# A change to a kernel

A Trainium2 kernel in raw Bass. Each change is traced through the code before it is run; then its result is given, and at the end why.

## The inputs

From the reference program:

~~~python
kernel_name = 'mk_cond_resid_d4_seqx_r4_c012d0'
~~~

The reference program's inputs, by name, type and shape:

~~~text
x: float32 [64, 64, 512]
itok_B_0_15: int32 [64]
itok_B_0_6: int32 [64]
itok_Bx257_0_4111: int32 [64, 257]
itok_B_37_3939: int32 [64]
itok_B_0_7: int32 [64]
fside_8xS_0: float32 [8, 64]
L0_cond_W: float32 [16, 512, 512]
L0_cond_b: float32 [16, 512]
L1_cond_W: float32 [512, 512]
L1_cond_A: float32 [8, 16, 512]
L1_cond_Bm: float32 [8, 512, 16]
L1_cond_scalings: float32 [8]
L2_cond_Wq: float32 [512, 512]
L2_cond_Wk: float32 [256, 512]
L2_cond_Wv: float32 [256, 512]
L2_cond_Wo: float32 [512, 512]
L2_cond_q_norm_scale: float32 [64]
L2_cond_k_norm_scale: float32 [64]
L2_cond_k_blocks: float32 [4112, 4, 16, 64]
L2_cond_v_blocks: float32 [4112, 4, 16, 64]
L3_cond_weights: float32 [8, 64, 64]
~~~

## The kernel

This version passes the check below. Parts that the changes do not touch are left out, as marked.

~~~python
import concourse.bass as bass
from concourse import mybir
from contextlib import ExitStack
F32 = mybir.dt.float32
F32R = mybir.dt.float32r
I32 = mybir.dt.int32
ALU = mybir.AluOpType
ACT = mybir.ActivationFunctionType
AX = mybir.AxisListType
NB, T, D = 64, 64, 512
P = 128
DC = D // P
NP = NB // 2
NE, NA, RANK, NS = 16, 8, 16, 8
H, G, HD = 8, 4, 64
GP = G // 2
BLK, NSLOT, NBLK = 16, 257, 4112
WIN = 256
NK = WIN + T
KVD = 2 * G * HD
WSLOT = (WIN + T) // BLK + 1
WHALF = (WSLOT + 1) // 2
NWIN = 254
RUNS = T // BLK + 1
NRUN = NB * RUNS
REAL_COLS = (0, 12, 12 + RUNS * BLK, 12 + RUNS * BLK + NRUN, 13 + RUNS * BLK + NRUN)
REALS = REAL_COLS[4] + 2 * HD
PREP_STEP = NP - 22
MERGE_PARTS = 4
ROW_STEP = NP - 5
EPS = 1e-6
NONE = 60000
BIG = float(2.0 ** 100)
NEGLEN = WIN + WSLOT * BLK
BITS = 9
PAIR = 2
ROWLEN = NK + 2 ** BITS
KV_SLOTS = 8
KV_AHEAD = 2
KV_EARLY = 4
PACE = 3
PV_INCS = 1
WARM, WARM_X, WARM_T, WARM_Q, WARM_KEYS = 9, 6, 6, 24, 26
OWN = P
BANK = 512
# ... lines 46 to 50 left out
def build(nc, a):
    ctx = ExitStack()
    with ctx:
        def sb(name, shape, dt=F32, scope=ctx):
            return scope.enter_context(nc.sbuf_tensor(name, shape, dt))
        def sem(name):
            return ctx.enter_context(nc.semaphore(name))
        old_pairs = a["kvrows"].rearrange("(q r) n -> q (r n)", r=PAIR)
        new_rows = nc.dram_tensor("new_rows", (NB * T, KVD), F32).ap()
        x2_dram = nc.dram_tensor("x2_dram", (NP, P, D), F32).ap()
        q_dram = nc.dram_tensor("q_dram", (NB, P, GP * P), F32).ap()
        writer = nc.dram_tensor("writer", (NBLK, BLK), I32).ap()
        tok_dram = nc.dram_tensor("tok_dram", (NB, RUNS * BLK), F32).ap()
        blk_dram = nc.dram_tensor("blk_dram", (NB, RUNS), F32).ap()
        ident = sb("ident", [P, P])
        iota = sb("iota", [P, WIN])
        gains = sb("gains", [P, 2, 4, 32])
        reals = sb("reals", [P, REALS])
        fcols, mrow, run_row, scaling = (reals[:, c0:c1] for c0, c1 in zip(REAL_COLS, REAL_COLS[1:]))
        gain_in = reals[:, REAL_COLS[4]:].rearrange("p (w d) -> p w d", w=2)
        numbers = sb("numbers", [P, 1 + 2 * NB], I32)
        own_len, kvl_row, ad_row = numbers[:, 0:1], numbers[:, 1:1 + NB], numbers[:, 1 + NB:]
# ... lines 73 to 97 left out
        rows = [sb(f"rows{i}", [P, ROWLEN]) for i in range(2)]
# ... lines 99 to 140 left out
        row_sum = sb("row_sum", [P, 2, G])
        recip = sb("recip", [P, 2, G])
        pt = sb("pt", [P, 2, 2, 2, P])
        pt2 = sb("pt2", [P, 2, P])
        ot_hi, ot_lo = (sb(n, [P, 2, DC, P], F32R) for n in ("ot_hi", "ot_lo"))
        x2_in, x3, x4 = x_in, bias_in, x1
        bd = sb("bd", [P, 2, P])
        sbias = sb("sbias", [P, 2, 1])
        banks = ctx.enter_context(nc.psum_tensor("banks", [P, 8 * BANK], F32))
        ps = [banks[:, BANK * i:BANK * (i + 1)] for i in range(8)]
        ps_l0, ps_t2, ps_t3, ps_t1, ps_q, ps_kv, ps_la, ps_l1 = ps
        ps_s = [banks[:, n:n + NK] for n in S0]
        ps_kt, ps_pt, ps_pt2, ps_x = ps[3], ps[4:6], ps[6][:, 0:GP * P], ps[7]
        ps_o = ps[6][:, GP * P:2 * GP * P]
        ps_last, ps_mix = ps[0:2], ps[2:4]
        ld_ids, ld_small, ld_ident, ld_la, ld_w1, ld_lb, ld_wq, ld_wkv, ld_late, ld_wo = (sem(n) for n in (
            "ld_ids", "ld_small", "ld_ident", "ld_la", "ld_w1", "ld_lb", "ld_wq", "ld_wkv", "ld_late", "ld_wo"))
        cols_i, win_idx_ready, win_loaded = sem("cols_i"), sem("win_idx_ready"), sem("win_loaded")
        dv = sem("dv")
        pool_set, gains_ready = sem("pool_set"), sem("gains_ready")
        runs_stored, runs_loaded, none_stored = sem("runs_stored"), sem("runs_loaded"), sem("none_stored")
# ... lines 162 to 167 left out
        l0_done, t1_done, la_done, h_done = sem("l0_done"), sem("t1_done"), sem("la_done"), sem("h_done")
        t2_done, qkv_done, t3_done = sem("t2_done"), sem("qkv_done"), sem("t3_done")
# ... lines 170 to 182 left out
        ld_pair = [sem(f"ld_pair{i}") for i in range(2)]
        g_old = [sem(f"g_old{i}") for i in range(KV_SLOTS)]
        g_new = [sem(f"g_new{i}") for i in range(KV_SLOTS)]
        s_shared, s_done, kt_done, pt_done, pv_done = sem("s_shared"), sem("s_done"), sem("kt_done"), sem("pt_done"), sem("pv_done")
        wo_done, l3_done = sem("wo_done"), sem("l3_done")
        ld_mask = sem("ld_mask")
        mask_ready, sm_ready, recip_ready = sem("mask_ready"), sem("sm_ready"), sem("recip_ready")
        pt0_ready, pt1_ready, pt2_ready, ot_ready = sem("pt0_ready"), sem("pt1_ready"), sem("pt2_ready"), sem("ot_ready")
        x3_ready, x4_ready = sem("x3_ready"), sem("x4_ready")
        e_ready, kt_ready, prob_ready = sem("e_ready"), sem("kt_ready"), sem("prob_ready")
        st_out = [sem(f"st_out{i}") for i in range(2)]
        SMALL_DMAS = 2
        IN_DMAS = 5
        TOK_PARTS = 4
        PAIR_DMAS = 5
        def loop(eng, step, slots, first, end, last):
            for n in range(first):
                step(n, n // slots, n % slots)
            with eng.Fori(first // slots, last // slots) as j:
                for s in range(slots):
                    step(j * slots + s, j, s)
            for n in range(last, end):
                step(n, n // slots, n % slots)
        COLUMN_PARTS, WHOLE = ((0, D // 2), (D // 2, D)), ((0, D),)
        def is_last(pair):
            return isinstance(pair, int) and pair == NP - 1
        def on(n, lag, count):
            return not isinstance(n, int) or 0 <= n - lag < count
        def wait(eng, semaphore, value):
            if not isinstance(value, int) or value > 0:
                eng.wait_ge(semaphore, value)
        waits_passed = {"pool": sem("pool_waits_passed"), "dve": sem("dve_waits_passed")}
        def wait_alone(eng, name, semaphore, value):
            wait(eng, semaphore, value)
            if not isinstance(value, int):
                eng.sem_inc(waits_passed[name], 1)
        block = ctx.enter_context(nc.Block())
        @block.sync
        def _(sp):
# ... lines 222 to 302 left out
            sp.dma_start(wo_stage, a["wo"]).then_inc(ld_wo, 16)
            for k in range(NP, NP + 4):
                phase_one(k, k // 2, k % 2)
            for s in range(2):
                sp.wait_ge(st_q[s], (NP // 2 - s) * 16)
                sp.wait_ge(st_x2[s], NP // 2 * 16)
            sp.wait_ge(pool_set, 3)
            for s in range(2):
                sp.dma_start(mask[:, s, 0:T], a["own"]).then_inc(ld_mask, 16)
                sp.dma_start(mask[:, s, NK:], a["own"]).then_inc(ld_mask, 16)
            def load_queries(b, s):
                wait(sp, s_done, b * G - 3 * G if not isinstance(b, int) or b >= 4 else 0)
                if isinstance(b, int) and b == NB - 2:
                    sp.wait_ge(st_q[1], NP // 2 * 16)
                sp.dma_start(q_in[:, s, :, :].rearrange("p g m -> p (g m)"),
                             q_dram[bass.ds(b, 1)].rearrange("o p n -> (o p) n")).then_inc(ld_q[s], 16)
            for b in range(2):
                load_queries(b, b)
            def phase_two(b, j, s):
                if on(b, -2, NB):
                    load_queries(b + 2, (s + 2) % 4)
                if s % 2 == 0 and on(b, 6, NB):
                    k, t = (b // 2 if isinstance(b, int) else j * 2 + s // 2) - 3, 1 - s // 2
                    for i, (n0, n1) in enumerate(COLUMN_PARTS if is_last(k) else WHOLE):
                        sp.wait_ge(x4_ready, k + 1 + i)
                        sp.dma_start(a["out"][bass.ds(k, 1), :, n0:n1].rearrange("o p d -> (o p) d"), x4[:, t, n0:n1]).then_inc(st_out[t], 16)
                if s % 2 == 0 and on(b, 2, NB):
                    k, t = (b // 2 if isinstance(b, int) else j * 2 + s // 2) - 1, 1 - s // 2
                    wait(sp, x4_ready, k - 1)
                    sp.dma_start(x2_in[:, t, :], x2_dram[bass.ds(k, 1)].rearrange("o p d -> (o p) d")).then_inc(ld_pair[t], 16)
                    for h in range(2):
                        u = sp.value_load(ids_sb[0:1, 1, bass.ds(k * 2 + h, 1)], min_val=0, max_val=NS - 1)
                        sp.dma_start(bd[T * h:T * h + T, t, T * h:T * h + T],
                                     a["w3"][bass.ds(u, 1)].rearrange("o c d -> (o c) d")).then_inc(ld_pair[t], 16)
                        sp.dma_start(sbias[T * h:T * h + T, t, :],
                                     a["b3"][bass.ds(u, 1)].rearrange("o d n -> (o d) n")).then_inc(ld_pair[t], 16)
            loop(sp, phase_two, 4, 8, NB + 6, NB - 4)
            for t in range(2):
                sp.wait_ge(st_out[t], (NP // 2 + (len(COLUMN_PARTS) - 1 if t == (NP - 1) % 2 else 0)) * 16)
                sp.wait_ge(st_kv[t], NP // 2 * 16)
            sp.wait_ge(writer_stored, 48)
            sp.wait_ge(none_stored, 16)
        @block.gpsimd
        def _(pool):
            nc.gpsimd.memset(none_i[:, :], NONE).then_inc(pool_set, 1)
            nc.gpsimd.memset(neg_half[:, :], -0.5).then_inc(pool_set, 1)
            pool.wait_ge(win_idx_ready, 1)
            for w in range(2):
                pool.indirect_dma_start(out=win_i[:, w, :], out_offset=None, in_=a["windows"],
                                        in_offset=bass.IndirectOffsetOnAxis(ap=icol[:, 4 + w:5 + w], axis=0)).then_inc(win_loaded, 16)
            def store_writers():
                pool.wait_ge(none_stored, 16)
                pool.wait_ge(merged_ready, 1)
                for m in range(3):
                    n = P if m < 2 else NB
                    pool.indirect_dma_start(out=writer, out_offset=bass.IndirectOffsetOnAxis(ap=wr_idx[0:n, m:m + 1], axis=0),
                                            in_=merged_i[0:n, m, :], in_offset=None,
                                            bounds_check=NBLK - 1, oob_is_err=False).then_inc(writer_stored, 16)
            def load_writers(w0, w1):
                pool.wait_ge(writer_stored, 48)
                pool.wait_ge(cols_i, 1)
                for w in range(w0, min(w1, WHALF)):
                    pool.indirect_dma_start(out=table_i[:, w, :], out_offset=None, in_=writer,
                                            in_offset=bass.IndirectOffsetOnAxis(ap=win_both[:, w:w + 1], axis=0)).then_inc(
                                                table_loaded, 16)
            def sum_x_bias(k, j, s):
                pool.wait_ge(ld_in[s], IN_DMAS * 16 * (j + 1) - (2 * 16 if isinstance(s, int) and s == 0 else 0))
                nc.gpsimd.tensor_tensor(xb[:, s, :], x_in[:, s, :], bias_in[:, s, :], ALU.add).then_inc(xb_ready, 1)
            SIDE = {PREP_STEP + 3 * MERGE_PARTS: store_writers}
# ... lines 372 to 403 left out
            def gather_old(b):
                s = b % KV_SLOTS
                if b >= KV_SLOTS:
                    pool.wait_ge(pv_done, PV_INCS * (b - KV_SLOTS + 1))
                if s == ROT0 // (3 * KVD) and b < KV_SLOTS:
                    pool.wait_ge(q_last, 1)
                n = b - KV_AHEAD - PACE + 1
                if n >= 0:
                    pool.wait_ge(s_done, G * n + 2)
                pool.indirect_dma_start(out=kv[:, s, 0:PAIR, :].rearrange("p c n -> p (c n)"), out_offset=None, in_=old_pairs,
                                        in_offset=bass.IndirectOffsetOnAxis(ap=idx[:, b, 0:1], axis=0)).then_inc(g_old[s], 16)
            def gather_first():
                pool.wait_ge(idx_ready, 1)
                pool.wait_ge(l0_done, NP)
                for b in range(KV_EARLY):
                    gather_old(b)
            SIDE[NP - 1] = gather_first
            loop(pool, phase_one, 2, 4, NP + 1, PREP_STEP)
            def last_pow(g0, g1, count):
                t = (NP - 1) % 2
                pool.wait_ge(ss_ready, count)
                nc.gpsimd.tensor_tensor(rms[:, t, g0:g1], ss[:, t, g0:g1], neg_half[:, g0:g1], ALU.pow).then_inc(rms_ready, 1)
            last_pow(8, 12, NP)
            pool.wait_ge(h_done, NP)
            pool.wait_ge(qkv_done, NP)
            nc.gpsimd.memset(bd[:, :, :], 0.0).then_inc(pool_set, 1)
            last_pow(0, 8, NP + 1)
            pool.wait_ge(rot_ready, NP - 1)
            pool.wait_ge(tab_ready, NP)
            def gather_new(b):
                s = b % KV_SLOTS
                n = b - PACE
# ... lines 436 to 439 left out
                pool.indirect_dma_start(out=kv[0:OWN, s, 2, :], out_offset=None, in_=new_rows,
                                        in_offset=bass.IndirectOffsetOnAxis(ap=idx[0:OWN, b, 3:4], axis=0)).then_inc(g_new[s], 16)
                pool.wait_ge(g_old[s], 16 * (b // KV_SLOTS + 1))
                for c in range(2):
# ... lines 444 to 460 left out
        def _(pe):
            def keep_warm(count):
                for _ in range(count):
                    nc.tensor.transpose(ps_l0[:, 0:P], ident[:, :], ident[:, :])
            def warm_up(count):
                for _ in range(count):
                    nc.tensor.matmul(ps_l1[:, 0:P], none_i[:, 0:P].bitcast(F32), none_i[:, P:2 * P].bitcast(F32), start=True, stop=True)
# ... lines 468 to 487 left out
            def transpose_x2(k, r):
                pe.wait_ge(x2_ready, k)
                wait(pe, x2lo_ready, k - 1)
                for c in range(DC):
                    last = nc.tensor.transpose(ps_t2[:, c * P:(c + 1) * P], x2[:, r, c * P:(c + 1) * P], ident[:, :])
                last.then_inc(t2_done, 1)
# ... lines 494 to 529 left out
            def transpose_queries(k, s):
                if isinstance(k, int) and k == NP + 1:
                    pe.wait_ge(q_last, 1)
                else:
                    pe.wait_ge(rot_ready, k - 1)
                wait(pe, qt_ready, k - 2)
                for c in range(DC):
                    last = nc.tensor.transpose(ps_t3[:, c * P:(c + 1) * P], q_rot[:, s, c * P:(c + 1) * P], ident[:, :])
                last.then_inc(t3_done, 1)
# ... lines 539 to 604 left out
            def transpose_keys(b, j, s, p):
                if p == 0:
                    pe.wait_ge(g_old[s], 16 * (j + 1))
                    pe.wait_ge(g_new[s], 48 * (j + 1))
                wait(pe, kt_ready, 2 * b + p)
                for c in range(2):
                    nc.tensor.transpose(ps_kt[:, T + c * P:T + (c + 1) * P], kv[:, s, c, p * P:(p + 1) * P], ident[:, :])
                last = nc.tensor.transpose(own_kt, kv[:, s, 2, p * P:(p + 1) * P], ident[:, :])
                last.then_inc(kt_done, 1)
# ... lines 614 to 616 left out
            def phase_two(b, j, s):
# ... lines 618 to 621 left out
                def scores():
                    pe.wait_ge(ld_q[s % 4], 16 * (j * 2 + s // 4 + 1))
                    wait(pe, sm_ready, G * b)
                    pe.wait_ge(kt_ready, 2 * b + 2)
                    def piece(g, n0, n1):
                        r0, k0 = HD * (g % 2), T * (1 - g % 2)
                        return nc.tensor.matmul(banks[:, S0[g] + n0:S0[g] + n1], q_in[r0:r0 + HD, s % 4, g // 2, :],
                                                kt[r0:r0 + HD, s % 2, g // 2, k0 + n0:k0 + n1], start=True, stop=True)
# ... lines 630 to 632 left out
                    piece(3, P, NK)
                    piece(2, 0, BANK - NK).then_inc(s_done, 1)
                    pe.wait_ge(s_shared, b + 1)
                    piece(3, 0, P).then_inc(s_done, 1)
                def transpose_probs():
                    pe.wait_ge(prob_ready, G * b)
                    wait(pe, pt2_ready, b - 1)
                    wait(pe, ot_ready, b - 1)
                    for p in range(GP):
                        last = nc.tensor.transpose(ps_pt2[:, p * P:(p + 1) * P], prob[:, r % 2, (5 * p + 2) * P:(5 * p + 3) * P], ident[:, :])
                    last.then_inc(pt_done, 1)
                    for p, copied in ((0, pt0_ready), (1, pt1_ready)):
                        wait(pe, copied, b - 1)
                        for q in range(2):
                            for c in range(2):
                                last = nc.tensor.transpose(ps_pt[p][:, (q * 2 + c) * P:(q * 2 + c + 1) * P],
                                                           prob[:, r % 2, (5 * p + 3 * q + c) * P:(5 * p + 3 * q + c + 1) * P], ident[:, :])
                        last.then_inc(pt_done, 1)
                def values():
                    pe.wait_ge(pt0_ready, b)
                    pe.wait_ge(pt1_ready, b)
                    pe.wait_ge(pt2_ready, b)
                    wait(pe, ot_ready, b - 1)
                    for p in range(GP):
                        for c in range(2):
                            for q in range(2):
                                v0 = G * HD + (2 * p + q) * HD
                                nc.tensor.matmul(ps_o[HD * q:HD * q + HD, p * P:(p + 1) * P], kv[:, r, c, v0:v0 + HD], pt[:, p, q, c, :],
                                                 start=(c == 0 and p == 0), stop=False, skip_group_check=True)
                    for p in range(GP):
                        for q in range(2):
                            v0 = G * HD + (2 * p + q) * HD
                            last = nc.tensor.matmul(ps_o[HD * q:HD * q + HD, p * P:(p + 1) * P], kv[T * q:T * q + T, r, 2, v0:v0 + HD],
                                                    pt2[T * q:T * q + T, p, :], start=False, stop=(p == GP - 1), skip_group_check=True)
                    last.then_inc(pv_done, 1)
                def project(chunks, out, n0=0, n1=D):
                    for c in chunks:
                        for n, (o_part, w_part) in enumerate(((ot_hi, wo_hi), (ot_hi, wo_lo), (ot_lo, wo_hi))):
                            last = nc.tensor.matmul(out[:, n0:n1], o_part[:, pair_s, c, :], w_part[:, c, n0:n1],
                                                    start=(c == 0 and n == 0), stop=(c == DC - 1 and n == 2))
                    return last
# ... lines 674 to 678 left out
                if second_half and not behind_probs and not is_last(pair):
                    project(range(DC // 2, DC), ps_x).then_inc(wo_done, 1)
                if on(b, 1, NB):
                    transpose_probs()
                if second_half and behind_probs:
                    project(range(DC // 2, DC), ps_x).then_inc(wo_done, 1)
                if on(b, -1, NB):
                    transpose_keys(b + 1, j + (s == KV_SLOTS - 1), (s + 1) % KV_SLOTS, 1)
                if first_half:
                    pe.wait_ge(ot_ready, 2 * pair + 2)
                    if isinstance(b, int) and b == 3:
                        pe.wait_ge(wo_hi_ready, 1)
                        pe.wait_ge(wo_lo_ready, DC)
                    if is_last(pair):
                        for i, (n0, n1) in enumerate(COLUMN_PARTS):
                            project(range(DC), ps_last[i], n0, n1).then_inc(wo_done, 1)
                    else:
                        wait(pe, x4_ready, pair)
                        project(range(DC // 2), ps_x)
                if behind_probs:
                    values()
                if second_half:
                    pe.wait_ge(ld_pair[pair_s], PAIR_DMAS * 16 * (j * 2 + s // 4))
                    for i, (n0, n1) in enumerate(COLUMN_PARTS if is_last(pair) else WHOLE):
                        pe.wait_ge(x3_ready, pair + 1 + i)
                        nc.tensor.matmul((ps_mix[i] if is_last(pair) else ps_x)[:, n0:n1], bd[:, pair_s, :], x3[:, pair_s, n0:n1],
                                         start=True, stop=True).then_inc(l3_done, 1)
                if on(b, 1, NB) and not behind_probs:
                    values()
            loop(pe, phase_two, KV_SLOTS, KV_SLOTS, NB + 3, NB - KV_SLOTS)
        @block.scalar
        def _(act):
            act.dma_start(numbers[:, :], a["numbers"]).then_inc(ld_small, 16)
            act.dma_start(reals[:, :], a["reals"]).then_inc(ld_small, 16)
            act.wait_ge(ld_w1, 16)
            nc.scalar.activation(w1_hi[:, :, :], w1_stage, ACT.Copy).then_inc(w_hi_ready, 1)
            def copy_queries(k, j, s):
                act.wait_ge(t3_done, k - 1)
                wait(act, st_q[s], 16 * j - 16)
                nc.scalar.activation(q_t[:, s, :, :, :], ps_t3[:, :].rearrange("p (c h t) -> p h c t", c=DC, h=2),
                                     ACT.Copy).then_inc(qt_ready, 1)
            def store_queries(k, s):
                act.wait_ge(qt_ready, k - 1)
                act.dma_start(q_dram[bass.ds(k * 2 - 4, 2)].rearrange("h p n -> p h n"),
                              q_t[:, s, :, :, :].rearrange("p h c t -> p h (c t)")).then_inc(st_q[s], 16)
            def phase_one(k, j, s):
                r = 1 - s
                if on(k, 1, NP):
                    act.wait_ge(t2_done, k)
                    wait(act, qkv_done, k - 1)
                    nc.scalar.activation(x2t_hi[:, :, :].rearrange("p c t -> p (c t)"), ps_t2[:, :], ACT.Copy).then_inc(x2hi_ready, 1)
                if on(k, 2, NP) and not (isinstance(k, int) and k == NP):
# ... lines 731 to 763 left out
            act.wait_ge(h_done, NP)
            act.wait_ge(qkv_done, NP)
            nc.scalar.activation(wo_hi[:, :, :], wo_stage, ACT.Copy).then_inc(wo_hi_ready, 1)
            phase_one(NP + 1, (NP + 1) // 2, (NP + 1) % 2)
            def copy_keys(b, s, p):
                act.wait_ge(kt_done, 2 * b + p + 1)
                wait(act, s_done, G * b - G if not isinstance(b, int) or b >= 2 else 0)
                nc.scalar.activation(kt[:, s % 2, p, :], ps_kt[:, 0:T + NK], ACT.Copy).then_inc(kt_ready, 1)
            for p in range(GP):
                copy_keys(0, 0, p)
            def phase_two(b, j, s):
                def exps(g):
                    act.wait_ge(sm_ready, G * b + g + 1)
                    wait(act, pt_done, 3 * b - 3)
                    nc.scalar.activation(prob[:, s % 2, g * NK:(g + 1) * NK], sm[:, s % 2, g, :], ACT.Exp, bias=neg_max[:, s % 2, g:g + 1],
                                         scale=-1.0, accum_out=row_sum[:, s % 2, g:g + 1]).then_inc(e_ready, 1)
                def copy_second():
                    act.wait_ge(pt_done, 3 * b)
                    wait(act, pv_done, b - 1)
                    nc.scalar.activation(pt[:, 1, :, :, :].rearrange("p q c t -> p (q c t)"), ps_pt[1][:, :], ACT.Copy).then_inc(pt1_ready, 1)
                def copy_own():
                    act.wait_ge(pt_done, 3 * b - 2)
                    nc.scalar.activation(pt2[:, :, :].rearrange("p q t -> p (q t)"), ps_pt2[:, 0:GP * P], ACT.Copy).then_inc(pt2_ready, 1)
                if on(b, -1, NB):
                    copy_keys(b + 1, s + 1, 0)
                ramp = isinstance(b, int) and b < 4
                early = 1 if s % 2 == 1 or ramp else G
                if on(b, 0, NB):
                    for g in range(early):
                        exps(g)
# ... lines 794 to 803 left out
                if on(b, 1, NB):
                    pair = (b - 1) // 2 if isinstance(b, int) else j * 2 + (s - 1) // 2
                    h = (s - 1) % 2
                    act.wait_ge(pv_done, b)
                    wait(act, wo_done, pair - 1)
                    nc.scalar.activation(ot_hi[:, ((s - 1) % 4) // 2, :, T * h:T * h + T],
                                         ps_o[:, 0:2 * P].rearrange("p (c t) -> p c t", c=2 * GP), ACT.Copy).then_inc(othi_ready, 1)
            loop(act, phase_two, 4, 4, NB + 1, NB - 4)
        @block.vector
        def _(dve):
            chain = [0]
            def link(ins):
                chain[0] += 1
                ins.then_inc(dv, 1)
                dve.wait_ge(dv, chain[0])
            V = nc.vector
# ... lines 820 to 825 left out
            link(V.tensor_tensor(icol[:, 4:5], icol[:, 3:4], fcols[:, BROW:BROW + 1], ALU.add))
            V.tensor_tensor(icol[:, 5:6], icol[:, 6:7], fcols[:, BROW:BROW + 1], ALU.add).then_inc(win_idx_ready, 1)
            link(V.tensor_scalar(scol[:, 1:2], own_len, float(WIN), None, ALU.is_ge))
            link(V.tensor_tensor(scol[:, 2:3], scol[:, 1:2], icol[:, 1:2], ALU.mult))
# ... lines 830 to 853 left out
            def take_tables():
                dve.wait_ge(win_loaded, 32)
                link(V.tensor_copy(win_f[:, :, :], win_i[:, :, :]))
                link(V.tensor_copy(win_both[NB:P, :], win_i[NB:P, 0, 0:WHALF]))
                link(V.tensor_copy(win_both[0:NB, 0:WSLOT - WHALF], win_i[0:NB, 0, WHALF:]))
                link(V.tensor_copy(win_both[0:NB, WSLOT - WHALF:], win_i[0:NB, 0, WSLOT - 1:]))
                V.tensor_copy(scol[:, 5:6], scol[:, 3:4]).then_inc(cols_i, 1)
                for m in range(3):
                    for h in range(2 if m < 2 else 1):
                        link(V.tensor_copy(run_col[T * h:T * h + T, m:m + 1], win_f[T * h:T * h + T, 1, 2 * m + h:2 * m + h + 1]))
            def merge_runs(m, part):
                n = P if m < 2 else NB
                if part == 0:
                    dve.wait_ge(runs_loaded, (1 + TOK_PARTS) * 16)
                    count_later(m, n)
                for o in range(BLK * part // MERGE_PARTS, BLK * (part + 1) // MERGE_PARTS):
                    link(V.tensor_tensor_reduce(later[0:n, :], same[0:n, m, :], tok_row[0:n, :, o], 1.0, 0.0, ALU.mult, ALU.max,
                                                accum_out=merged[0:n, m, o:o + 1]))
                if part == MERGE_PARTS - 1:
                    name_writers(m, n)
            def count_later(m, n):
                link(V.tensor_scalar(same[0:n, m, :], blk_row[0:n, :], run_col[0:n, m:m + 1], None, ALU.is_equal))
                link(V.scalar_tensor_tensor(later[0:n, :], run_row[0:n, :], fcols[0:n, R0 + m:R0 + m + 1], same[0:n, m, :],
                                            ALU.is_gt, ALU.mult, accum_out=cnt[0:n, m:m + 1]))
            def name_writers(m, n):
                link(V.scalar_tensor_tensor(wr_idx[0:n, m:m + 1], cnt[0:n, m:m + 1], 8192.0, run_col[0:n, m:m + 1], ALU.mult, ALU.add))
                link(V.tensor_scalar(merged2[0:n, m, :], merged[0:n, m, :], 0.0, NONE + 1.0, ALU.is_equal, ALU.mult))
                link(V.scalar_tensor_tensor(merged_i[0:n, m, :], merged[0:n, m, :], -1.0, merged2[0:n, m, :], ALU.add, ALU.add))
                if m == 2:
                    V.tensor_copy(scol[:, 6:7], scol[:, 3:4]).then_inc(merged_ready, 1)
            def make_rows():
                link(V.memset(rows[0][:, NEGLEN:], 0.0))
                link(V.tensor_scalar(win_f[:, 0, :], win_f[:, 0, :], float(BLK), None, ALU.mult))
                link(V.tensor_tensor(rows[0][0:NB, WIN:NEGLEN].rearrange("p (w o) -> p w o", o=BLK),
                                     win_f[0:NB, 0, :].unsqueeze(2).to_broadcast([NB, WSLOT, BLK]),
                                     mrow[0:NB, 0:BLK].unsqueeze(1).to_broadcast([NB, WSLOT, BLK]), ALU.add))
                dve.wait_ge(table_loaded, 16 * WHALF)
                link(V.tensor_copy(rows[0][NB:P, WIN:WIN + WHALF * BLK], table_i[NB:P, :, :].rearrange("p w o -> p (w o)")))
                link(V.tensor_copy(rows[0][NB:P, WIN + WHALF * BLK:NEGLEN],
                                   table_i[0:NB, 0:WSLOT - WHALF, :].rearrange("p w o -> p (w o)")))
                link(V.tensor_copy(rows[0][:, 0:WIN], rows[0][:, WIN:WIN + 1].to_broadcast([P, WIN])))
            def shift_rows(part):
                for i in range(3 * part, min(3 * part + 3, BITS - 1)):
                    n = BITS - 1 - i
                    size = NK + 2 ** n - 1
                    src, dst = rows[i % 2], rows[(i + 1) % 2]
                    link(V.tensor_tensor(shifted[:, 0:size], src[:, 2 ** n:2 ** n + size], src[:, 0:size], ALU.subtract))
                    link(V.scalar_tensor_tensor(dst[:, 0:size], shifted[:, 0:size], bits[:, n:n + 1], src[:, 0:size], ALU.mult, ALU.add))
                if part == 2:
                    link(V.tensor_tensor(shifted[:, 0:T], rows[0][:, WIN - 1:NK - 1], rows[0][:, WIN:NK], ALU.subtract))
                    link(V.scalar_tensor_tensor(rows[0][:, NK:NK + T], shifted[:, 0:T], bits[:, 0:1], rows[0][:, WIN:NK], ALU.mult, ALU.add))
                    V.tensor_copy(rows[0][:, WIN:NK], rows[0][:, NK:NK + T]).then_inc(rows_ready, 1)
            def take_indices():
                dve.wait_ge(idx_t, 1)
                tview = ps_la[:, P:].rearrange("p (c w b) -> p c w b", c=3, w=2)
                V.tensor_scalar(idx[:, :, 0], tview[:, 0, 0, :], 1.0 / PAIR, None, ALU.mult)
                for c in range(PAIR):
                    V.tensor_copy(idx[:, :, 1 + c], tview[:, c, 1, :])
                V.tensor_copy(idx[:, :, 3], tview[:, 2, 1, :]).then_inc(idx_ready, 1)
# ... lines 913 to 937 left out
            SIDE = {2: take_tables, ROW_STEP: make_rows, NP - 1: take_indices}
# ... lines 939 to 943 left out
            def add_x1(k, s):
                dve.wait_ge(l0_done, k + 1)
                dve.wait_ge(xb_ready, k + 1)
                wait(dve, t1_done, k - 1)
                wait(dve, x2_ready, k - 1)
                V.tensor_tensor(x1[:, s, :], ps_l0[:, :], xb[:, s, :], ALU.add).then_inc(x1_ready, 1)
            def split_x2(k):
                dve.wait_ge(x2hi_ready, k)
                V.tensor_tensor(x2t_lo[:, :, :].rearrange("p c t -> p (c t)"), ps_t2[:, :],
                                x2t_hi[:, :, :].rearrange("p c t -> p (c t)").bitcast(F32), ALU.subtract).then_inc(x2lo_ready, 1)
            def split_inputs(i):
                dve.wait_ge(w_hi_ready, 2 + i)
                V.tensor_tensor(wqkv_lo[:, :, D * i:D * i + D], wqkv_stage[:, :, D * i:D * i + D],
                                wqkv_hi[:, :, D * i:D * i + D].bitcast(F32), ALU.subtract).then_inc(wqkv_lo_ready, 1)
            def phase_one(k, j, s):
# ... lines 959 to 983 left out
                elif on(k, 1, NP):
# ... lines 985 to 991 left out
                    for w, src, g0, n in ((0, ps_q, 0, 8), (1, ps_kv, 8, 4)):
# ... lines 993 to 997 left out
                        last = V.tensor_tensor(rot_b[:, g0:g0 + n, 32:64], u[:, :, 0:32], t[:, 3, :].unsqueeze(1).to_broadcast([P, n, 32]),
                                               ALU.mult)
                    last.then_inc(ab_ready, 1)
                if on(k, 0, NP):
                    dve.wait_ge(h_done, k + 1)
                    wait(dve, t2_done, k - 1)
                    wait(dve, st_x2[s], 16 * j)
                    V.tensor_tensor(x2[:, s, :], ps_l1[:, :], x1[:, s, :], ALU.add).then_inc(x2_ready, 1)
            loop(dve, phase_one, 2, 4, NP + 2, PREP_STEP)
            def make_mask(b, s):
                wait(dve, sm_ready, G * b - G)
                V.tensor_copy(mask[:, s % 2, NK - 1:NK], beyond[:, bass.ds(b, 1)])
                V.tensor_scalar(mask[:, s % 2, T:NK - 1], iota[:, 0:WIN - 1], first_key[:, bass.ds(b, 1)], BIG,
                                ALU.is_lt, ALU.mult).then_inc(mask_ready, 1)
            dve.wait_ge(wo_hi_ready, 1)
            for c in range(DC):
                V.tensor_tensor(wo_lo[:, c, :], wo_stage[:, c, :], wo_hi[:, c, :].bitcast(F32), ALU.subtract).then_inc(wo_lo_ready, 1)
            dve.wait_ge(ld_late, 16)
            dve.wait_ge(ld_mask, 4 * 16)
            make_mask(0, 0)
            def phase_two(b, j, s):
                def copy_first():
                    dve.wait_ge(pt_done, 3 * b - 1)
                    wait(dve, pv_done, b - 1)
                    V.tensor_copy(pt[:, 0, :, :, :].rearrange("p q c t -> p (q c t)"), ps_pt[0][:, :]).then_inc(pt0_ready, 1)
                def split_outputs():
                    dve.wait_ge(othi_ready, b)
                    h, t = (s - 1) % 2, ((s - 1) % 4) // 2
                    V.tensor_tensor(ot_lo[:, t, :, T * h:T * h + T], ps_o[:, 0:2 * P].rearrange("p (c t) -> p c t", c=2 * GP),
                                    ot_hi[:, t, :, T * h:T * h + T].bitcast(F32), ALU.subtract).then_inc(ot_ready, 1)
                added, finished = s % 2 == 0 and on(b, 4, NB), s % 2 == 1 and on(b, 5, NB)
                pair, pair_s = (b // 2 if isinstance(b, int) else j * 2 + s // 2) - 2, s // 2
                def masked(g):
                    dve.wait_ge(s_done, G * b + G)
                    wait_alone(dve, "dve", e_ready, G * b + g - 2 * G + 1)
                    k0 = T * (1 - g % 2)
                    V.tensor_tensor_reduce(sm[:, s % 2, g, :], ps_s[g], mask[:, s % 2, k0:k0 + NK], 1.0, 3.0e38,
                                           ALU.add, ALU.min, accum_out=neg_max[:, s % 2, g:g + 1]).then_inc(sm_ready, 1)
                if on(b, 0, NB):
                    dve.wait_ge(mask_ready, b + 1)
                    masked(0)
                if finished:
                    wait(dve, st_out[pair_s], 16 * (j - 1))
                    for i, (n0, n1) in enumerate(COLUMN_PARTS if is_last(pair) else WHOLE):
                        dve.wait_ge(l3_done, pair + 1 + i)
                        dve.wait_ge(x3_ready, pair + 1 + i)
                        V.scalar_tensor_tensor(x4[:, pair_s, n0:n1], (ps_mix[i] if is_last(pair) else ps_x)[:, n0:n1], sbias[:, pair_s, 0:1],
                                               x3[:, pair_s, n0:n1], ALU.add, ALU.add).then_inc(x4_ready, 1)
                if on(b, 0, NB):
                    masked(1)
                if s % 2 == 1 and on(b, 1, NB):
                    copy_first()
                if on(b, 0, NB):
                    masked(2)
                    masked(3)
                if added:
                    dve.wait_ge(ld_pair[pair_s], PAIR_DMAS * 16 * j)
                    for i, (n0, n1) in enumerate(COLUMN_PARTS if is_last(pair) else WHOLE):
                        dve.wait_ge(wo_done, pair + 1 + i)
                        V.tensor_tensor(x3[:, pair_s, n0:n1], (ps_last[i] if is_last(pair) else ps_x)[:, n0:n1], x2_in[:, pair_s, n0:n1],
                                        ALU.add).then_inc(x3_ready, 1)
                if s % 2 == 0 and on(b, 1, NB):
                    copy_first()
                if on(b, 0, NB):
                    dve.wait_ge(e_ready, G * b + G)
                    wait(dve, prob_ready, G * b - G)
                    V.reciprocal(recip[:, s % 2, :], row_sum[:, s % 2, :]).then_inc(recip_ready, 1)
                    dve.wait_ge(recip_ready, b + 1)
                    for g in range(G):
                        V.tensor_scalar(prob[:, s % 2, g * NK:(g + 1) * NK], prob[:, s % 2, g * NK:(g + 1) * NK], recip[:, s % 2, g:g + 1], None,
                                        ALU.mult).then_inc(prob_ready, 1)
                if on(b, -1, NB):
                    make_mask(b + 1, s + 1)
                if on(b, 1, NB):
                    split_outputs()
            loop(dve, phase_two, 4, 8, NB + 4, NB - 4)
def kernel(x, itok_B_0_15, itok_B_0_6, itok_Bx257_0_4111, itok_B_37_3939, itok_B_0_7, fside_8xS_0, L0_cond_W, L0_cond_b,
           L1_cond_W, L1_cond_A, L1_cond_Bm, L1_cond_scalings, L2_cond_Wq, L2_cond_Wk, L2_cond_Wv, L2_cond_Wo,
           L2_cond_q_norm_scale, L2_cond_k_norm_scale, L2_cond_k_blocks, L2_cond_v_blocks, L3_cond_weights):
    import numpy as np
    import concourse.bacc as bacc
    from concourse.bass_utils import run_bass_kernel_spmd
    A = np.ascontiguousarray
# ... lines 1081 to 1121 left out
    arrays.update({
# ... lines 1123 to 1129 left out
        "numbers": A(np.concatenate([np.tile(kvl, 2)[:, None], np.broadcast_to(kvl, (P, NB)),
# ... lines 1131 to 1137 left out
    aps = {n: nc.dram_tensor("in_" + n, v.shape, mybir.dt.from_np(v.dtype), kind="ExternalInput").ap() for n, v in arrays.items()}
    aps["out"] = nc.dram_tensor("out", (NP, P, D), F32, kind="ExternalOutput").ap()
# ... lines 1140 to 1143 left out
~~~

## The check

Each version is built for the chip and then run in the instruction-level simulator with its race detector on. The run must end, and the outputs must be finite and agree with the reference within bounds. A version can fail by a data race, a semaphore race, a deadlock, NaN or inf, wrong values, a read of memory that it has not written, or a refusal by the build. The simulator fills memory that was never written with NaN and refuses most reads of bytes that still belong to an earlier tile.

## Change 1, to the kernel above

~~~diff
--- before.py
+++ after.py
@@ -63,6 +63,7 @@
         tok_dram = nc.dram_tensor("tok_dram", (NB, RUNS * BLK), F32).ap()
         blk_dram = nc.dram_tensor("blk_dram", (NB, RUNS), F32).ap()
         ident = sb("ident", [P, P])
+        eyes = sb("eyes", [P, T])
         iota = sb("iota", [P, WIN])
         gains = sb("gains", [P, 2, 4, 32])
         reals = sb("reals", [P, REALS])
@@ -144,15 +145,16 @@
         pt2 = sb("pt2", [P, 2, P])
         ot_hi, ot_lo = (sb(n, [P, 2, DC, P], F32R) for n in ("ot_hi", "ot_lo"))
         x2_in, x3, x4 = x_in, bias_in, x1
-        bd = sb("bd", [P, 2, P])
-        sbias = sb("sbias", [P, 2, 1])
+        w3 = sb("w3", [P, 2, T])
+        sbias = sb("sbias", [P, 2, 2])
+        w3_in = sb("w3_in", [P, 2, T])
         banks = ctx.enter_context(nc.psum_tensor("banks", [P, 8 * BANK], F32))
         ps = [banks[:, BANK * i:BANK * (i + 1)] for i in range(8)]
         ps_l0, ps_t2, ps_t3, ps_t1, ps_q, ps_kv, ps_la, ps_l1 = ps
         ps_s = [banks[:, n:n + NK] for n in S0]
         ps_kt, ps_pt, ps_pt2, ps_x = ps[3], ps[4:6], ps[6][:, 0:GP * P], ps[7]
         ps_o = ps[6][:, GP * P:2 * GP * P]
-        ps_last, ps_mix = ps[0:2], ps[2:4]
+        ps_last, ps_mix = ps[0:2], (ps[7][:, 0:D // 2], ps[5][:, 0:D // 2])
         ld_ids, ld_small, ld_ident, ld_la, ld_w1, ld_lb, ld_wq, ld_wkv, ld_late, ld_wo = (sem(n) for n in (
             "ld_ids", "ld_small", "ld_ident", "ld_la", "ld_w1", "ld_lb", "ld_wq", "ld_wkv", "ld_late", "ld_wo"))
         cols_i, win_idx_ready, win_loaded = sem("cols_i"), sem("win_idx_ready"), sem("win_loaded")
@@ -188,13 +190,13 @@
         ld_mask = sem("ld_mask")
         mask_ready, sm_ready, recip_ready = sem("mask_ready"), sem("sm_ready"), sem("recip_ready")
         pt0_ready, pt1_ready, pt2_ready, ot_ready = sem("pt0_ready"), sem("pt1_ready"), sem("pt2_ready"), sem("ot_ready")
-        x3_ready, x4_ready = sem("x3_ready"), sem("x4_ready")
+        x3_ready, x4_ready, w3_ready = sem("x3_ready"), sem("x4_ready"), sem("w3_ready")
         e_ready, kt_ready, prob_ready = sem("e_ready"), sem("kt_ready"), sem("prob_ready")
         st_out = [sem(f"st_out{i}") for i in range(2)]
         SMALL_DMAS = 2
         IN_DMAS = 5
         TOK_PARTS = 4
-        PAIR_DMAS = 5
+        PAIR_DMAS = 7
         def loop(eng, step, slots, first, end, last):
             for n in range(first):
                 step(n, n // slots, n % slots)
@@ -306,7 +308,8 @@
             for s in range(2):
                 sp.wait_ge(st_q[s], (NP // 2 - s) * 16)
                 sp.wait_ge(st_x2[s], NP // 2 * 16)
-            sp.wait_ge(pool_set, 3)
+            sp.wait_ge(h_done, NP)
+            sp.wait_ge(qkv_done, NP)
             for s in range(2):
                 sp.dma_start(mask[:, s, 0:T], a["own"]).then_inc(ld_mask, 16)
                 sp.dma_start(mask[:, s, NK:], a["own"]).then_inc(ld_mask, 16)
@@ -323,22 +326,25 @@
                     load_queries(b + 2, (s + 2) % 4)
                 if s % 2 == 0 and on(b, 6, NB):
                     k, t = (b // 2 if isinstance(b, int) else j * 2 + s // 2) - 3, 1 - s // 2
-                    for i, (n0, n1) in enumerate(COLUMN_PARTS if is_last(k) else WHOLE):
-                        sp.wait_ge(x4_ready, k + 1 + i)
-                        sp.dma_start(a["out"][bass.ds(k, 1), :, n0:n1].rearrange("o p d -> (o p) d"), x4[:, t, n0:n1]).then_inc(st_out[t], 16)
+                    for i, (n0, n1) in enumerate(COLUMN_PARTS):
+                        if i == 0 or is_last(k):
+                            sp.wait_ge(x4_ready, k + 1 + i)
+                        sp.dma_start(a["out"][bass.ds(k, 1), :, n0:n1].rearrange("o (h c) n -> c (o h) n", h=2),
+                                     x4[T * i:T * i + T, t, :].rearrange("c (h n) -> c h n", h=2)).then_inc(st_out[t], 16)
                 if s % 2 == 0 and on(b, 2, NB):
                     k, t = (b // 2 if isinstance(b, int) else j * 2 + s // 2) - 1, 1 - s // 2
                     wait(sp, x4_ready, k - 1)
                     sp.dma_start(x2_in[:, t, :], x2_dram[bass.ds(k, 1)].rearrange("o p d -> (o p) d")).then_inc(ld_pair[t], 16)
                     for h in range(2):
                         u = sp.value_load(ids_sb[0:1, 1, bass.ds(k * 2 + h, 1)], min_val=0, max_val=NS - 1)
-                        sp.dma_start(bd[T * h:T * h + T, t, T * h:T * h + T],
+                        sp.dma_start(w3_in[T * h:T * h + T, t, :],
                                      a["w3"][bass.ds(u, 1)].rearrange("o c d -> (o c) d")).then_inc(ld_pair[t], 16)
-                        sp.dma_start(sbias[T * h:T * h + T, t, :],
-                                     a["b3"][bass.ds(u, 1)].rearrange("o d n -> (o d) n")).then_inc(ld_pair[t], 16)
+                        for i in range(2):
+                            sp.dma_start(sbias[T * i:T * i + T, t, h:h + 1],
+                                         a["b3"][bass.ds(u, 1)].rearrange("o d n -> (o d) n")).then_inc(ld_pair[t], 16)
             loop(sp, phase_two, 4, 8, NB + 6, NB - 4)
             for t in range(2):
-                sp.wait_ge(st_out[t], (NP // 2 + (len(COLUMN_PARTS) - 1 if t == (NP - 1) % 2 else 0)) * 16)
+                sp.wait_ge(st_out[t], NP // 2 * len(COLUMN_PARTS) * 16)
                 sp.wait_ge(st_kv[t], NP // 2 * 16)
             sp.wait_ge(writer_stored, 48)
             sp.wait_ge(none_stored, 16)
@@ -424,9 +430,6 @@
                 pool.wait_ge(ss_ready, count)
                 nc.gpsimd.tensor_tensor(rms[:, t, g0:g1], ss[:, t, g0:g1], neg_half[:, g0:g1], ALU.pow).then_inc(rms_ready, 1)
             last_pow(8, 12, NP)
-            pool.wait_ge(h_done, NP)
-            pool.wait_ge(qkv_done, NP)
-            nc.gpsimd.memset(bd[:, :, :], 0.0).then_inc(pool_set, 1)
             last_pow(0, 8, NP + 1)
             pool.wait_ge(rot_ready, NP - 1)
             pool.wait_ge(tab_ready, NP)
@@ -636,6 +639,8 @@
                     piece(3, 0, P).then_inc(s_done, 1)
                 def transpose_probs():
                     pe.wait_ge(prob_ready, G * b)
+                    if s % 2 == 1 and on(b, 5, NB):
+                        pe.wait_ge(x4_ready, pair)
                     wait(pe, pt2_ready, b - 1)
                     wait(pe, ot_ready, b - 1)
                     for p in range(GP):
@@ -698,12 +703,21 @@
                 if behind_probs:
                     values()
                 if second_half:
-                    pe.wait_ge(ld_pair[pair_s], PAIR_DMAS * 16 * (j * 2 + s // 4))
-                    for i, (n0, n1) in enumerate(COLUMN_PARTS if is_last(pair) else WHOLE):
-                        pe.wait_ge(x3_ready, pair + 1 + i)
-                        nc.tensor.matmul((ps_mix[i] if is_last(pair) else ps_x)[:, n0:n1], bd[:, pair_s, :], x3[:, pair_s, n0:n1],
-                                         start=True, stop=True).then_inc(l3_done, 1)
-                if on(b, 1, NB) and not behind_probs:
+                    pe.wait_ge(w3_ready, pair + 1)
+                    pe.wait_ge(x3_ready, pair + 1)
+                    if not behind_probs and on(b, 1, NB):
+                        values()
+                    if is_last(pair):
+                        pe.wait_ge(x4_ready, pair)
+                    for i, (n0, n1) in enumerate(COLUMN_PARTS):
+                        if i == 1 and is_last(pair):
+                            pe.wait_ge(x3_ready, pair + 2)
+                        for h in range(2):
+                            last = nc.tensor.matmul(ps_mix[h][T * i:T * i + T, :], w3[T * h:T * h + T, pair_s, :],
+                                                    x3[T * h:T * h + T, pair_s, n0:n1], start=True, stop=True, skip_group_check=True)
+                        if i == 1 or is_last(pair):
+                            last.then_inc(l3_done, 1)
+                elif on(b, 1, NB):
                     values()
             loop(pe, phase_two, KV_SLOTS, KV_SLOTS, NB + 3, NB - KV_SLOTS)
         @block.scalar
@@ -784,6 +798,17 @@
                 def copy_own():
                     act.wait_ge(pt_done, 3 * b - 2)
                     nc.scalar.activation(pt2[:, :, :].rearrange("p q t -> p (q t)"), ps_pt2[:, 0:GP * P], ACT.Copy).then_inc(pt2_ready, 1)
+                if s % 2 == 1 and on(b, 5, NB):
+                    pair, pair_s = (b // 2 if isinstance(b, int) else j * 2 + s // 2) - 2, s // 2
+                    wait(act, st_out[pair_s], 2 * 16 * (j - 1))
+                    act.wait_ge(ld_pair[pair_s], PAIR_DMAS * 16 * j)
+                    for i in range(2 if is_last(pair) else 1):
+                        rows = slice(T * i, T * i + T) if is_last(pair) else slice(0, P)
+                        act.wait_ge(l3_done, pair + 1 + i)
+                        for h in range(2):
+                            last = nc.scalar.activation(x4[rows, pair_s, D // 2 * h:D // 2 * (h + 1)], ps_mix[h][rows, :], ACT.Identity,
+                                                        bias=sbias[rows, pair_s, h:h + 1])
+                        last.then_inc(x4_ready, 1)
                 if on(b, -1, NB):
                     copy_keys(b + 1, s + 1, 0)
                 ramp = isinstance(b, int) and b < 4
@@ -808,7 +833,7 @@
                     wait(act, wo_done, pair - 1)
                     nc.scalar.activation(ot_hi[:, ((s - 1) % 4) // 2, :, T * h:T * h + T],
                                          ps_o[:, 0:2 * P].rearrange("p (c t) -> p c t", c=2 * GP), ACT.Copy).then_inc(othi_ready, 1)
-            loop(act, phase_two, 4, 4, NB + 1, NB - 4)
+            loop(act, phase_two, 4, 8, NB + 4, NB - 4)
         @block.vector
         def _(dve):
             chain = [0]
@@ -1009,6 +1034,8 @@
                 V.tensor_copy(mask[:, s % 2, NK - 1:NK], beyond[:, bass.ds(b, 1)])
                 V.tensor_scalar(mask[:, s % 2, T:NK - 1], iota[:, 0:WIN - 1], first_key[:, bass.ds(b, 1)], BIG,
                                 ALU.is_lt, ALU.mult).then_inc(mask_ready, 1)
+            for h in range(2):
+                link(V.tensor_copy(eyes[T * h:T * h + T, :], ident[T * h:T * h + T, T * h:T * h + T]))
             dve.wait_ge(wo_hi_ready, 1)
             for c in range(DC):
                 V.tensor_tensor(wo_lo[:, c, :], wo_stage[:, c, :], wo_hi[:, c, :].bitcast(F32), ALU.subtract).then_inc(wo_lo_ready, 1)
@@ -1025,7 +1052,7 @@
                     h, t = (s - 1) % 2, ((s - 1) % 4) // 2
                     V.tensor_tensor(ot_lo[:, t, :, T * h:T * h + T], ps_o[:, 0:2 * P].rearrange("p (c t) -> p c t", c=2 * GP),
                                     ot_hi[:, t, :, T * h:T * h + T].bitcast(F32), ALU.subtract).then_inc(ot_ready, 1)
-                added, finished = s % 2 == 0 and on(b, 4, NB), s % 2 == 1 and on(b, 5, NB)
+                added = s % 2 == 0 and on(b, 4, NB)
                 pair, pair_s = (b // 2 if isinstance(b, int) else j * 2 + s // 2) - 2, s // 2
                 def masked(g):
                     dve.wait_ge(s_done, G * b + G)
@@ -1036,13 +1063,6 @@
                 if on(b, 0, NB):
                     dve.wait_ge(mask_ready, b + 1)
                     masked(0)
-                if finished:
-                    wait(dve, st_out[pair_s], 16 * (j - 1))
-                    for i, (n0, n1) in enumerate(COLUMN_PARTS if is_last(pair) else WHOLE):
-                        dve.wait_ge(l3_done, pair + 1 + i)
-                        dve.wait_ge(x3_ready, pair + 1 + i)
-                        V.scalar_tensor_tensor(x4[:, pair_s, n0:n1], (ps_mix[i] if is_last(pair) else ps_x)[:, n0:n1], sbias[:, pair_s, 0:1],
-                                               x3[:, pair_s, n0:n1], ALU.add, ALU.add).then_inc(x4_ready, 1)
                 if on(b, 0, NB):
                     masked(1)
                 if s % 2 == 1 and on(b, 1, NB):
@@ -1056,6 +1076,8 @@
                         dve.wait_ge(wo_done, pair + 1 + i)
                         V.tensor_tensor(x3[:, pair_s, n0:n1], (ps_last[i] if is_last(pair) else ps_x)[:, n0:n1], x2_in[:, pair_s, n0:n1],
                                         ALU.add).then_inc(x3_ready, 1)
+                    wait(dve, l3_done, pair - 1)
+                    V.tensor_tensor(w3[:, pair_s, :], w3_in[:, pair_s, :], eyes[:, :], ALU.add).then_inc(w3_ready, 1)
                 if s % 2 == 0 and on(b, 1, NB):
                     copy_first()
                 if on(b, 0, NB):
@@ -1070,7 +1092,7 @@
                     make_mask(b + 1, s + 1)
                 if on(b, 1, NB):
                     split_outputs()
-            loop(dve, phase_two, 4, 8, NB + 4, NB - 4)
+            loop(dve, phase_two, 4, 8, NB + 3, NB - 4)
 def kernel(x, itok_B_0_15, itok_B_0_6, itok_Bx257_0_4111, itok_B_37_3939, itok_B_0_7, fside_8xS_0, L0_cond_W, L0_cond_b,
            L1_cond_W, L1_cond_A, L1_cond_Bm, L1_cond_scalings, L2_cond_Wq, L2_cond_Wk, L2_cond_Wv, L2_cond_Wo,
            L2_cond_q_norm_scale, L2_cond_k_norm_scale, L2_cond_k_blocks, L2_cond_v_blocks, L3_cond_weights):
~~~

### Trace

1. Hunks in order.
 - `eyes` [P,T] is new. `bd` gives way to `w3`, `w3_in` [P,2,T]; `sbias` becomes [P,2,2].
 - `ps_mix` moves from banks 2,3 to bank 7 and bank 5, columns 0:256.
 - Semaphore `w3_ready` is new; `PAIR_DMAS` goes 5 to 7.
 - SP: `pool_set` 3 is replaced by `h_done`, `qkv_done`; the store is split by partition half; the loads of `w3_in` and `sbias` are reshaped; the final `st_out` count changes.
 - Pool: the `bd` memset and two waits go.
 - PE: `transpose_probs` gains an `x4_ready` wait; l3 becomes four K=64, M=64 matmuls; `values()` moves ahead of l3.
 - ACT: x4 is now made here; the loop becomes (4, 8, NB+4, NB-4).
 - DVE: `eyes` is built, x4 is removed, the `w3` add is added, and the loop ends at NB+3.

2. Arithmetic. Old: `bd`ᵀ·x3 + bias + x3. New: w3 = w3_in + eye, so w3ᵀ·x3 already holds the residual, and `ACT.Identity` adds the bias. Output `ps_mix[h][T*i+c, n]` = result for half h, row c, column 256i+n. x4[T*i+c, 256h+n] takes it. The store for i views `out[k,:,n0:n1]` as `c (o h) n`, and x4 rows T*i as `c h n`; these agree. o and h merge because the o stride P·D equals 2·64·D. `sbias[T*i+c, t, h]` holds b3 of half h for both i. `eyes` copies `ident[T*h.., T*h..]` on the same partitions. Values agree.

3. Load counts. One x2 DMA plus, for each h, one w3 and two bias DMAs: 1+2·3 = 7. DVE at b=4 (s=0, j=1) waits 112 on `ld_pair[0]`; SP loaded pair 0 at b=2 with t=0. At b=6, `ld_pair[1]` is 112 from SP b=4, t=1. At b=8, j=2, it waits 224. ACT at b=5 (j=1) waits 112, at b=9 it waits 224. Correct.

4. Does `w3_in` get overwritten while `w3` is being formed? SP loads pair k after `wait(sp, x4_ready, k - 1)`, so x4 of pair k-2 is done; that followed l3, which followed `w3_ready`. Closed. `w3[pair_s]` is rewritten after `wait(dve, l3_done, pair - 1)`, so l3 of pair-2 is done. The x3 write stands before that wait, but it follows `ld_pair`, whose issue followed x4 of pair-2, so its reader has finished. `sbias` is covered by the same x4 wait.

5. x4 aliases x1. ACT writes it for the first time at b=5. Earlier x1 readers are PE transposes and the DVE add into x2; ACT waits `l3_done`, behind PE's `x3_ready`, behind DVE's phase two. Rewriting for pair 2 at b=9 waits `2*16*(j-1)` = 32 on `st_out[0]`, both halves of pair 0, issued by SP at b=6. Closed by that line.

6. Bank 5 is also `ps_pt[1]`. Could l3 (h=1) overwrite probabilities still to be copied? `values()` waits `pt1_ready >= b`, and both placements put it before the l3 matmuls. Could the next transposes overwrite the mix before ACT reads it? For odd b≥5 `transpose_probs` waits `x4_ready >= pair`. The PE definition of `pair` is among the omitted lines, but the first half at b=3 has to be pair 0 and its existing `wait(pe, x4_ready, pair)` protects `ps_x`; so at b=5 pair is 1 and the wait means pair 0 is read. At b=65 there are no transposes, and the last l3 (b=66) waits `x4_ready >= 31` itself. Pair 30's l3 at b=64 lies behind the b=63 transposes, which waited 30.

7. Bank 7: the projection fills it, DVE reads it into x3, and l3 waits `x3_ready`. The next projection waits `x4_ready >= pair`. Closed. For the last pair, ACT may read partitions 0:64 of banks 7 and 5 while PE writes 64:128 for i=1. The Trainium skill's PSUM page says accesses to different quadrants of one bank do not collide, so this is allowed. Within l3, row tile 0 writes only bank 7 and row tile 64 only bank 5, so two row tiles do not meet in one bank. Every matmul has `start=True`; clearing covers only the written quadrants.

8. Could the new waits form a cycle? PE odd step b waits for x4, made at the top of ACT step b. ACT step b-1 needs `pv_done >= b-1`, given in PE step b-1. ACT needs `l3_done`, also PE step b-1, and `ld_pair`, `st_out` from SP's earlier steps. In PE even steps, `values()` waited behind `x3_ready` before too (non-`behind_probs`). DVE's added block precedes `copy_first` there, and needs `wo_done` from PE ahead of it and `l3_done >= pair-1`, an older pair. No cycle appears.

9. The last trips. DVE runs b=0..66: added at b=66 for pair 31, with two x3 increments, then `w3`. PE runs to 66: l3 increments at i=0 and i=1, after `x3_ready` 32 and 33. ACT runs to 67: pair 31, s=3, waits `l3_done` 32, 33, giving `x4_ready` 32, 33. SP at b=68 stores with t=1. The final wait 16·2·16 = 512 per `st_out` equals 16 pairs × 2 DMAs × 16. ACT steps 65..67 have both `on(b,0)` and `on(b,1)` false; lines 794 to 803 are omitted, and the printed branches are guarded.

10. `elif on(b, 1, NB): values()` loses `not behind_probs`. If `behind_probs` can hold in a step without `second_half`, `values()` runs twice and `pv_done` is over-counted. The definition is left out. The line `if behind_probs: values()` has no `on(b,1)` guard, and its projection has no `is_last` guard, so the name is restricted to some steps; whether those are always second-half steps cannot be read. This stays open.

11. SP's `pool_set` 3 stood behind `ss_ready`, `h_done` and `qkv_done` on Pool. The latter two are now waited directly; only `ss_ready` of the three is not. Whether `mask` lies over a scratch tile of the norm is in omitted lines. SP also waits for q and x2 stores.

12. Legality. lhsT and rhs both start at T*h, output at T*i: positions 0 or 64, allowed. Identity takes a [rows,1] bias, and reads PSUM into SBUF. ACT's local `rows` shadows only inside its own function. `eyes` is linked before use. The summed sizes of the SBUF tensors grow by 264 bytes per partition.

13. Weighing: the riskiest new access is l3 into bank 5, closed by `values()` before it and by `x4_ready` in `transpose_probs`. The remaining doubts are the unseen definition of `behind_probs` and the `pool_set` wait that SP drops. No printed line shows a fault, so a pass is forecast.

Verdict before the run: it passes the check (chance of passing: 73 in 100).

### Result

The version passed the check. It also gave the right result on a Trainium2 chip.

## Why change 1 passed

A near version failed with a data race:

~~~text
PsumBankConflict: PSUM bank conflict (core 0): PE WRITE(banks) and the earlier Activation READ(banks) both use PSUM bank 7, partitions 0-31, and nothing orders them: the earlier instruction is Activation instruction #899 and engine PE is only synchronized with Activation instructions through #898.
Prior Instruction I-6329 : ACT Activation wait:S[l3_done]>=31 out=[dt.float32@x1_set:[[1024, 128], [1, 256]]] in=[dt.float32@banks_set+3584:[[4096, 128], [1, 256]], dt.float32@sbias_set:[[4, 128], [1, 1]], 1, 0] func=ActivationFunctionType.Identity 
[cut]
~~~

From that version to this one:

~~~diff
--- before.py
+++ after.py
@@ -708,4 +708,6 @@
                     if not behind_probs and on(b, 1, NB):
                         values()
+                    if is_last(pair):
+                        pe.wait_ge(x4_ready, pair)
                     for i, (n0, n1) in enumerate(COLUMN_PARTS):
                         if i == 1 and is_last(pair):
~~~

The tightest place is the last pair. `ps_mix` is now bank 7 and bank 5 for every pair; the old kernel sent the last pair's mix to banks 2 and 3, clear of `ps_x`. For pairs up to 30, `wait(pe, x4_ready, pair)` before `project(range(DC // 2), ps_x)` keeps PE off bank 7 until ACT has read the previous mix. That wait sits in the `else` of `is_last(pair)`, so pair 31, projected into `ps_last`, never meets it. `transpose_probs`, with its own `x4_ready` wait, does not run at b=65 either. Only the added `pe.wait_ge(x4_ready, pair)`, with value 31, orders the last l3 behind ACT's reads of pair 30.

The near version differs in exactly those two lines. Its message gives ACT I-6329 waiting `l3_done>=31` (pair 30) and reading at `banks_set+3584`, which is 7·512, bank 7, half h=0. The PE write is not named by id in the printed part. The repair places it after the added wait, and the l3 matmul there that touches partitions 0-31 of bank 7 is the first one of pair 31 (i=0, h=0), which writes partitions 0-63. The deciding rule, two engines on one bank and quadrant must be ordered, is in the message and the Trainium skill's PSUM page.

The trace in hindsight. Step 6 decided it: "the last l3 (b=66) waits `x4_ready >= 31` itself" is the line whose absence failed the near version. Step 7 is false for the last pair: "The next projection waits `x4_ready >= pair`" holds only through pair 30; pair 31 takes the `is_last` branch, projects into banks 0 and 1, and has no such wait. Bank 7 there rests on step 6's line. Steps 10 and 11 rested on left-out lines: `behind_probs` and the memory behind `mask`. The pass settles both for this run: no double `values()` and no harm from the `pool_set` wait that SP drops. The chip's right result agrees with step 7's claim on separate quadrants.

To carry over. When a result buffer moves onto a PSUM bank that earlier iterations also use, check whether the peeled last iteration still passes the wait that frees that bank, since a special branch may skip it.
